# A change to a kernel

A Trainium2 kernel in raw Bass. Each change is traced through the code before it is run; then its result is given, and at the end why.

## The inputs

From the reference program:

~~~python
kernel_name = 'mk_flamingo_gated_d4_seqx_r4_6a131f'
~~~

The reference program's inputs, by name, type and shape:

~~~text
x: float32 [16, 256, 256]
ctx_1024: float32 [16, 256, 256]
mask_BxS2_bk1: bool [16, 256]
g_xattn: float32 [4]
g_ffn: float32 [4]
L0_xattn_Wq: float32 [256, 256]
L0_xattn_Wk: float32 [256, 256]
L0_xattn_Wv: float32 [256, 256]
L0_xattn_Wo: float32 [256, 256]
L0_xattn_lambda_q1: float32 [8]
L0_xattn_lambda_k1: float32 [8]
L0_xattn_lambda_q2: float32 [8]
L0_xattn_lambda_k2: float32 [8]
L0_xattn_subln_w: float32 [16]
L0_ffn_cn_w1: float32 [256, 256]
L0_ffn_cn_b1: float32 [256]
L0_ffn_cn_w2: float32 [256, 128]
L0_ffn_cn_b2: float32 [128]
L0_ffn_cn_w3: float32 [128, 64]
L0_ffn_cn_b3: float32 [64]
L0_ffn_cn_w4: float32 [64, 1]
L0_ffn_cn_b4: float32 [1]
L0_ffn_gc_w1: float32 [256, 128]
L0_ffn_gc_b1: float32 [128]
L0_ffn_gc_w2: float32 [128, 64]
L0_ffn_gc_b2: float32 [64]
L0_ffn_gc_w3: float32 [64, 1]
L0_ffn_gc_b3: float32 [1]
L0_ffn_adaptive_range: float32 [1]
L1_xattn_Wq: float32 [256, 512]
L1_xattn_Wkv: float32 [256, 1024]
L1_xattn_Wo: float32 [512, 256]
L1_xattn_ln_x_g: float32 [256]
L1_xattn_ln_x_b: float32 [256]
L1_xattn_ln_l_g: float32 [256]
L1_xattn_ln_l_b: float32 [256]
L1_xattn_ln_o_g: float32 [256]
L1_xattn_ln_o_b: float32 [256]
L1_ffn_router_w: float32 [256, 8]
L1_ffn_router_b: float32 [8]
L1_ffn_routed_w1: float32 [8, 256, 128]
L1_ffn_routed_w3: float32 [8, 256, 128]
L1_ffn_routed_w2: float32 [8, 128, 256]
L1_ffn_shared_w1: float32 [2, 256, 128]
L1_ffn_shared_w3: float32 [2, 256, 128]
L1_ffn_shared_w2: float32 [2, 128, 256]
L2_xattn_Wq: float32 [256, 256]
L2_xattn_bq: float32 [256]
L2_xattn_Wk: float32 [256, 256]
L2_xattn_bk: float32 [256]
L2_xattn_Wv: float32 [256, 256]
L2_xattn_bv: float32 [256]
L2_xattn_Wo: float32 [256, 256]
L2_xattn_bo: float32 [256]
L2_ffn_q_w: float32 [256, 256]
L2_ffn_q_b: float32 [256]
L2_ffn_k_w: float32 [256, 128]
L2_ffn_k_b: float32 [128]
L2_ffn_v_w: float32 [256, 128]
L2_ffn_v_b: float32 [128]
L2_ffn_o_w: float32 [256, 256]
L2_ffn_o_b: float32 [256]
L2_ffn_router_w: float32 [256, 8]
L2_ffn_router_b: float32 [8]
L2_ffn_w1: float32 [8, 256, 512]
L2_ffn_b1: float32 [8, 512]
L2_ffn_w2: float32 [8, 512, 256]
L2_ffn_b2: float32 [8, 256]
L3_xattn_Wq: float32 [256, 256]
L3_xattn_bq: float32 [256]
L3_xattn_Wk: float32 [256, 256]
L3_xattn_bk: float32 [256]
L3_xattn_Wv: float32 [256, 256]
L3_xattn_bv: float32 [256]
L3_ffn_w1: float32 [1024, 256]
L3_ffn_b1: float32 [1024]
L3_ffn_w2: float32 [256, 1024]
L3_ffn_b2: float32 [256]
~~~

## The kernel

This version passes the check below. Parts that the changes do not touch are left out, as marked.

~~~python
from contextlib import ExitStack
import numpy as np
import concourse.bass as bass
from concourse import mybir
P = 128
BATCH, T, D = 16, 256, 256
SLOTS = 2
PASSES = BATCH // SLOTS
TT = T // P
FC = D // P
EPS = 1e-5
LAMBDA_INIT = 0.8 - 0.6 * float(np.exp(-0.3 * 12))
L1_HEADS, L1_DIM = 8, 64
L1_KEYS = 2 * T
KT = L1_KEYS // P
MOE1, MOE1_ROUTED, MOE1_COLS = 10, 8, 2 * 128 + 2 * 128 + 256
MOE2, MOE2_COLS = 8, 2 * 512 + 4 * 256
STREAM_COLS = 2 * MOE2_COLS
RING1, RING2 = STREAM_COLS // MOE1_COLS, 2
EXPS = 2
RSQRT_MAGIC = float(0x5F3759DF)
MASKED = 3.0e38
# ... lines 23 to 32 left out
U8 = mybir.dt.uint8
RESIDENT = [
    ("l0_wq", 512), ("l0_wk", 512), ("l0_wv", 512), ("l0_wo", 512),
# ... lines 36 to 42 stand in the diff
    ("l2_bo", 256), ("ones8", 1), ("ones16", 1),
# ... lines 44 to 52 stand in the diff
    def __init__(self, name, heads, dim, v_of, group):
        self.name, self.heads, self.dim, self.v_of = name, heads, dim, v_of
        self.rows = group
# ... lines 56 to 70 left out
L1 = HeadPlan("l1", L1_HEADS, L1_DIM, lambda h: h, 0)
# ... lines 72 to 75 left out
SIGNALS = {
    "s_ctxT": ("ctxT",), "s_xt": ("l0.ln", "f0.ln", "l1.cln", "l1.ln", "f1.ln", "l2.ln", "f2.ln", "l3.ln", "f3.ln"), "s_ms": ("l0.norm",),
    "s_xb": ("l2.bias",), "s_vinit": ("l0.init", "l1.init", "l2.init", "f2.init", "l3.init"),
    "s_xnT": ("l0.xT", "f0.xT", "f1.xT", "l2.xT", "f2.xT", "l3.xT", "f3.xT"),
# ... lines 80 to 82 left out
    "s_mT": ("l1.shift", "l3.shift"), "s_P": ("l0.exp", "l1.exp", "l2.exp", "f2.exp"), "s_P3": ("l3.exp",),
    "s_pv": ("l0.pv", "l1.pv", "l2.pv", "f2.pv"), "s_back": ("l0.back", "l1.back", "l2.back", "f2.back"),
    "s_o": ("l0.norm",), "s_aT": ("l0.oT", "l1.oT", "l2.oT", "f2.oT"),
# ... lines 86 to 92 stand in the diff
}
READ = {
    "ctxT": "s_ctxT", **{n: "s_xnT" for n in SIGNALS["s_xnT"]}, **{n: "s_lo" for n in SIGNALS["s_lo"]},
# ... lines 96 to 98 left out
    **{n: "s_aT" for n in SIGNALS["s_aT"]}, **{n: "s_xadd" for n in SIGNALS["s_xadd"]}, "f0.g1": "s_g", "f0.g2": "s_g", "f0.g3": "s_g",
    "f0.h1": "s_hid", "f0.h2": "s_hid", "f0.h3": "s_hid", "f0.t": "s_tht", "f0.cT": "s_cT", "l1.cT": "s_kvT", "l1.xT": "s_kvT",
# ... lines 101 to 104 left out
def steps_of(s, *names):
    return [(n.split(":")[0], s, int(n.split(":")[1]) if ":" in n else 0) for n in names]
def scores(plan, s):
    n = plan.name
    return [(n + ".max", s, u) for u in range(plan.units)] + [(n + ".shift", s, c) for c in range(plan.shifts)]
def values(plan, s):
    n, steps, backs = plan.name, [], 0
    for u in range(plan.units + 1):
        if u < plan.units:
            steps.append((n + ".exp", s, u))
        if u:
            steps.append((n + ".pv", s, u - 1))
        if u > 1 and (u - 1) // plan.units_per_item // 4 > backs:
            steps.append((n + ".back", s, backs))
            backs += 1
    return steps + [(n + ".back", s, k) for k in range(backs, plan.backs)]
def experts(n, s, count):
    return [(f"{n}.{what}", s, e) for e in range(count) for what in ("up", "down")]
def slot_steps(s):
    cycles = [(f"f0.{n}", s, c) for c in (1, 2) for n in ("cT", "h1", "h2", "h3", "t", "turn")]
    return (
# ... lines 126 to 132 stand in the diff
                   "f2.q", "f2.qs:0", "f2.qs:1") + scores(F2, s) + values(F2, s)
        + steps_of(s, "l3.init", "f2.oT", "f2.mla", "f2.xs", "f2.lg", "f2.gate", "f2.cTr", "f2.b2") + experts("f2", s, MOE2)
        + steps_of(s, "l3.ln", "l3.xT", "l3.q", "l3.max", "l3.shift", "l3.exp", "l3.pv", "f3.ln", "f3.xT", "f3.h:0", "f3.h:1",
                   "f3.out"))
def context_steps(s):
    lists = [
        steps_of(s, "l0.init", "ctxT", "l0.k", "l0.v", "l0.ks:0", "l0.ks:1"),
        steps_of(s, "l1.cln", "l1.cT", "l1.kc", "l1.vc"),
# ... lines 141 to 160 left out
COUNT = {sem: numbered(steps_named(*names)) for sem, names in SIGNALS.items()}
# ... lines 162 to 166 left out
BEFORE = {"l1": L0, "l2": L1, "f2": L2, "l3": F2}
def build(nc, x_in, ctx_in, mask_in, resident_in, stage_in, moe1_in, moe2_in, out):
    with ExitStack() as ctx:
        def sb(name, shape, dt=F32):
            return ctx.enter_context(nc.sbuf_tensor(name, shape, dt))
        def sem(name):
# ... lines 173 to 179 stand in the diff
            return W_[name].rearrange("p (k n) -> p k n", k=k)
        sel8q, sel8k, sel16q, sel16k = (sb(n, [P, 2, P], F32R) for n in ("sel8q", "sel8k", "sel16q", "sel16k"))
        sel1 = sb("sel1", [P, L1_HEADS, P], BF16)
        sel3 = sb("sel3b", [P, P], BF16)
        w2q = sb("w2q", [P, 8, D], FP8)
        tg = sb("tg", [P, 8])
        nlam = sb("nlam", [P, 4])
# ... lines 187 to 197 stand in the diff
        tmp = sb("tmp", [P, 512])
        stats = sb("stats", [P, TT, 6])
        mv = sb("mv", [P, TT, 2])
        ve = sb("ve", [P, 32])
        rs = sb("rs", [P, 32])
        nt = sb("nt", [P, 32])
        rc = sb("rc", [P, 32])
# ... lines 205 to 227 stand in the diff
            ob.append(sb(f"ob{s}", [P, 1024]))
            ob_hi.append(over(f"ob_hi{s}", [P, 4, T]))
            oth.append(sb(f"oth{s}", [P, 4, T]))
            oth_lo.append(over(f"oth_lo{s}", [P, 4, T]))
        mx = per_slot("mx", [P, TT, 32])
        mT = per_slot("mT", [P, T], BF16)
        gate = per_slot("gate", [P, TT, 8])
        rms = per_slot("rms", [P, 32])
# ... lines 236 to 241 left out
        s_res = sem("s_res")
        s_raw = [sem("s_raw0"), sem("s_raw1")]
        s_split_hi = sem("s_split_hi")
        s_split_lo = sem("s_split_lo")
        s_kept = [sem("s_kept0"), sem("s_kept1")]
        s_stage = sem("s_stage")
        s_setup = sem("s_setup")
        s_setup_act = sem("s_setup_act")
# ... lines 250 to 256 stand in the diff
            return S[name], COUNT[name][step, s, u]
        def full(eng, step, s, u=0):
            eng.wait_ge(S["s_wfull"], UNIT[step, s, u])
            return wbank[(UNIT[step, s, u] - 1) % 3]
        def by_heads(plan, s):
            return va[s][:, 0:1024].rearrange("p (k h d) -> p k h d", k=TT, h=16)
        def by_heads1(s):
            return va[s][:, :].rearrange("p (k h d) -> p k h d", k=KT, h=L1_HEADS)
        def tokens(buf, chunks=FC):
            return buf[:, 0:TT * chunks * P].rearrange("p (t c) -> p t c", t=TT)
        def spread_views(plan, buf, w, j):
            c = plan.shifts
# ... lines 269 to 274 stand in the diff
                    w[:, 512:768].rearrange("p (k n) -> p k n", k=1))
        def expert2(e):
            cols = slice(e % RING2 * MOE2_COLS, (e % RING2 + 1) * MOE2_COLS)
            return ksp[e % RING2][:, :, :].rearrange("p a t -> p (a t)"), stream_lo[:, cols]
        def split_buffers(e):
            i = e % 2
            return (va[i][:, 0:MOE2_COLS], ksp[i][:, :, :].rearrange("p a t -> p (a t)"), qsp[i][:, :, :].rearrange("p a t -> p (a t)"))
# ... lines 282 to 288 left out
        def _(pe):
# ... lines 290 to 296 left out
            def filled(mm):
                mm.then_inc(S["s_wfull"], 1)
# ... lines 299 to 319 left out
            def spread_attention(plan, what, s, u):
                st = plan.name
                if what in ("k", "q"):
# ... lines 323 to 325 left out
                    else:
                        pe.wait_ge(*after("s_xnT", st + ".xT", s))
# ... lines 328 to 360 left out
                elif what == "exp":
# ... lines 362 to 364 left out
                    for kt in range(TT):
                        for a in range(2):
                            c, b = plan.place(2 * u + a)
                            mm = pe.matmul(w[:, a * 512 + kt * T:a * 512 + (kt + 1) * T],
                                           ksp[s][b:b + plan.rows, c, kt * P:(kt + 1) * P],
                                           qsp[s][b:b + plan.rows, c, :], start=True, stop=True)
                    filled(mm)
# ... lines 372 to 377 stand in the diff
                        pe.wait_ge(*after("s_xt", "l1.ln", s))
                    filled(transpose_features(w, qz[s][:, 0:2, :] if what == "cT" else xt[s]))
                elif what == "q":
                    pe.wait_ge(*after("s_kvT", "l1.xT", s))
                    filled(by_features(take("l1.q", s), mat("l1_wq", FC), kvT[s][:, :, T:2 * T], 0, 4))
                elif what in ("kc", "kl"):
                    o = 0 if what == "kc" else T
                    if what == "kc":
                        pe.wait_ge(*after("s_kvT", "l1.cT", s))
                    filled(by_features(take("l1." + what, s), mat("l1_wkv", FC), kvT[s][:, :, o:o + T], 0, 4))
                elif what in ("vc", "vl"):
                    w = take("l1." + what, s)
                    wv = mat("l1_wkv", FC)[:, :, 512:1024]
                    o = 0 if what == "vc" else T
                    filled(by_tokens(w, kvT[s][:, :, o:o + T], wv, 512, FC))
                elif what == "max":
                    w = take("l1.max", s, u)
                    if u == 0:
                        pe.wait_ge(*after("s_qz", "l1.q", s))
# ... lines 397 to 405 stand in the diff
                    pe.wait_ge(*after("s_mp", "l1.shift", s))
                    filled(transpose_tokens(w, 1, lambda tt, j: mp1[:, tt, :]))
                elif what == "exp":
                    w = take("l1.exp", s, u)
                    if u == 0:
# ... lines 411 to 419 stand in the diff
                st = plan.name
                n = COUNT["s_P"][st + ".exp", s, u] - 1
                i = ITEM[st + ".pv", s, u - u % plan.units_per_item] - 1
                if plan.item_starts(u) and i >= 2:
                    pe.wait_ge(S["s_oT"], i - 1)
                if u == 0:
                    if plan is L1:
                        pe.wait_ge(*after("s_v1", "l1.vc", s))
                    pe.wait_ge(*(after("s_v1", "l1.vl", s) if plan is L1 else after("s_v", st + ".v", s)))
# ... lines 429 to 466 left out
            def ffn_0(what, s, c):
                w = take("f0." + what, s, c)
                if what == "g1":
                    pe.wait_ge(*after("s_gm", "f0.mean", s))
# ... lines 471 to 473 left out
                elif what == "g2":
                    pe.wait_ge(*after("s_g", "f0.g1", s))
                    mm = pe.matmul(w[0:64, 0:1], W_["gc_w2"], gsm[s][:, 2:3], start=True, stop=True)
                elif what == "g3":
                    pe.wait_ge(*after("s_gw", "f0.g3", s))
                    mm = pe.matmul(w[:, 0:1], qz[s][0:64, 4, 0:P], W_["gc_w3"][0:64, :], start=True, stop=True)
                elif what == "cT":
                    pe.wait_ge(*after("s_cur", "f0.turn", s, c - 1))
                    mm = transpose_features(w, tokens(ob[s]) if c == 1 else xt[s])
                elif what == "h1":
                    pe.wait_ge(*(after("s_cT", "f0.cT", s, c) if c else after("s_xnT", "f0.xT", s)))
                    mm = by_features(w, mat("cn_w1", FC), xnT[s], 0, 2)
                elif what == "h2":
                    pe.wait_ge(*after("s_hid", "f0.h1", s, c))
                    mm = by_features(w, mat("cn_w2", FC), oth[s], 0, 1)
                elif what == "h3":
                    pe.wait_ge(*after("s_hid", "f0.h2", s, c))
                    mm = pe.matmul(w[0:64, 0:T], W_["cn_w3"], oth[s][:, 2, :], start=True, stop=True)
                elif what == "t":
                    pe.wait_ge(*after("s_hid", "f0.h3", s, c))
# ... lines 494 to 497 left out
            def ffn_1(what, s, e):
                w1, w3, w2 = expert1(e)
                w = take("f1." + what, s, e)
                if what == "lg":
                    pe.wait_ge(*after("s_xnT", "f1.xT", s))
# ... lines 503 to 510 left out
            def ffn_2(what, s, e):
# ... lines 512 to 529 left out
                elif what == "up":
                    pe.wait_ge(S[f"s_moe2_{e % RING2}"], 32 * (e // RING2 + 1))
# ... lines 532 to 548 left out
            def layer_3(what, s):
# ... lines 550 to 554 left out
                elif what == "q":
                    pe.wait_ge(*after("s_xnT", "l3.xT", s))
# ... lines 557 to 564 left out
                elif what == "exp":
                    pe.wait_ge(*after("s_mT", "l3.shift", s))
                    for kt in range(TT):
                        o = w[:, kt * T:(kt + 1) * T]
                        for k in range(FC):
                            pe.matmul(o, qz[s][:, 2 + k, kt * P:(kt + 1) * P], qz[s][:, k, :], start=(k == 0), stop=False)
# ... lines 571 to 574 left out
                    v3 = va[s][:, 0:TT * (D + 1)].rearrange("p (k n) -> p k n", k=TT)
                    mm = by_tokens(w, oth[s][:, 0:2, :], v3, D + 1, TT, stride=512)
                filled(mm)
# ... lines 578 to 583 stand in the diff
                    pe.wait_ge(*after("s_hq", "f3.h", s, 1))
                    hq = ob[s][:, 0:512].bitcast(FP8).rearrange("p (m t) -> p m t", m=8)
                    filled(by_tokens(w, hq, w2q, D, 8))
            pe.wait_ge(s_res, 16)
            pe.wait_ge(s_setup, 1)
            with pe.Fori(0, PASSES) as it:
                for step, s, u in SCHEDULE:
# ... lines 591 to 597 left out
                    elif what == "xT" and stage != "l1":
                        w = take(step, s)
                        pe.wait_ge(*after("s_xt", stage + ".ln", s))
# ... lines 601 to 623 left out
        def _(act):
            act.wait_ge(s_res, 16)
# ... lines 626 to 629 left out
            for e in range(MOE2):
                raw, hi, _ = split_buffers(e)
# ... lines 632 to 634 left out
                act.activation(hi, raw, ACT.Copy).then_inc(s_split_hi, 1)
            for n in range(2):
                act.wait_ge(s_kept[n], 32 * (MOE2 // 2))
            act.wait_ge(s_setup, 3)
            def evac(out_ap, in_ap, sig):
                act.activation(out_ap, in_ap, ACT.Copy).then_inc(S[sig], 1)
            def chunks_of(w, n=FC):
                return w[:, 0:n * T].rearrange("p (c t) -> p c t", c=n)
# ... lines 643 to 672 left out
            def exps(plan, s, u):
# ... lines 674 to 677 left out
                scale = {"l0": 8 ** -0.5, "l1": 1.0 / L1_DIM, "l2": 0.25, "f2": 8 ** -0.5}[plan.name]
                act.activation(pt[:, n % EXPS, :], w[:, :], ACT.Exp, scale=scale).then_inc(S["s_P"], 1)
# ... lines 680 to 687 left out
            with act.Fori(0, PASSES) as it:
                for step, s, u in SCHEDULE:
# ... lines 690 to 711 left out
                    elif step == "f0.g3":
                        act.wait_ge(*after("s_g", "f0.g2", s))
                        act.activation(qz[s][0:64, 4, 0:P], onesf[0:64, :], ACT.Copy, scale=gsm[s][0:64, 3:4]).then_inc(S["s_gw"], 1)
                        w = full(act, step, s)
                        act.activation(gsm[s][:, 4:5], w[:, 0:1], ACT.Tanh, scale=0.5, bias=halfb[:, 1:2]).then_inc(S["s_g"], 1)
# ... lines 717 to 729 left out
                    elif step in ("l1.cT", "l1.xT"):
                        o, g, b = (0, "lnx_g", "lnx_b") if what == "cT" else (T, "lnl_g", "lnl_b")
                        w = full(act, step, s)
                        if what == "cT":
                            full(act, "l0.out", s)
                        for c in range(FC):
                            h = act.activation(kvT[s][:, c, o:o + T], w[:, c * T:(c + 1) * T], ACT.Identity,
                                               scale=W_[g][:, c:c + 1], bias=W_[b][:, c:c + 1])
# ... lines 738 to 749 stand in the diff
                        o = 0 if what == "vc" else TT
                        evac(by_heads1(s)[:, o:o + TT, :, 0:L1_DIM], w[:, :].rearrange("p (k h d) -> p k h d", k=TT, h=L1_HEADS), "s_v1")
                    elif step == "f1.gate":
                        act.wait_ge(*after("s_top", "f1.lg", s))
                        act.activation(gsm[s][:, 4:6], gsm[s][:, 2:4], ACT.Tanh, scale=0.5).then_inc(S["s_act"], 1)
# ... lines 755 to 767 left out
                    elif step in ("l3.q", "l3.k"):
                        o = 0 if what == "q" else 2
                        biased(qz[s][:, o:o + 2, :], full(act, step, s), W_["l3_b" + what], FC).then_inc(S["s_qk3"], 1)
# ... lines 771 to 779 left out
        def _(dve):
            chain = [0]
            def link(ins):
                chain[0] += 1
                ins.then_inc(S["s_dve"], 1)
                dve.wait_ge(S["s_dve"], chain[0])
# ... lines 786 to 802 left out
            def normalise(dst, src, twice=False):
# ... lines 804 to 807 left out
                if twice:
                    once = rc[:, 0:TT]
# ... lines 810 to 824 left out
            def spread_attention(plan, what, s, u):
# ... lines 826 to 851 left out
                elif what == "shift":
                    if u == 0:
# ... lines 854 to 861 left out
                        dve.tensor_tensor(g[:, :, :, aug + 1], hb, m, ALU.subtract).then_inc(S["s_mp"], 1)
                    w = full(dve, st + ".shift", s, u)
                    q = qsp[s][:, 4 * u:4 * u + 4, :]
                    dve.tensor_tensor(q, q.bitcast(F32), w[:, :].rearrange("p (c t) -> p c t", t=T), ALU.add).then_inc(S["s_qaug"], 1)
            def turn_maxima(step, s, heads, at):
# ... lines 867 to 869 left out
                dve.tensor_tensor(mp1[:, :, at + heads:at + 2 * heads], hb, m, ALU.subtract).then_inc(S["s_mp"], 1)
                w = full(dve, step, s)
                dve.tensor_copy(mT[s][:, :], w[:, 0:T]).then_inc(S["s_mT"], 1)
            def back(plan, s, k):
# ... lines 874 to 886 left out
                if plan is L0:
                    odd = rc[:, 0:32].rearrange("p (n two) -> p n two", two=2)[:, :, 1]
# ... lines 889 to 905 left out
            def turn0(s, cyc):
# ... lines 907 to 910 left out
                if cyc == 0:
                    dve.wait_ge(*after("s_g", "f0.g3", s))
                    link(dve.tensor_scalar(g[:, 5:6], g[:, 4:5], 0.7, None, ALU.mult))
                else:
                    dve.wait_ge(*after("s_cur", "f0.turn", s, cyc - 1))
                dve.wait_ge(*after("s_tht", "f0.t", s, cyc))
# ... lines 917 to 946 left out
            def gate1(s):
                g = gsm[s]
                at = g[:, 60:64]
# ... lines 950 to 960 left out
            def gate2(s):
                g = gsm[s]
                at, ex = g[:, 60:64], g[:, 16:32].rearrange("p (t n) -> p t n", t=TT)
                second = g[:, 32:48].rearrange("p (t n) -> p t n", t=TT)
# ... lines 965 to 971 left out
                link(dve.tensor_tensor(gate[s][:, :, :], gate[s][:, :, :], second, ALU.add))
                link(dve.tensor_tensor(gate[s][:, :, :], gate[s][:, :, :], ex, ALU.mult))
                link(dve.tensor_reduce(g[:, 4:6], gate[s][:, :, :], AX_X, ALU.add))
                link(dve.tensor_scalar(g[:, 4:6], g[:, 4:6], 1e-8, None, ALU.add))
                link(dve.reciprocal(g[:, 6:8], g[:, 4:6]))
                link(dve.tensor_scalar(g[:, 6:8], g[:, 6:8], tg[:, 6:7], 0.3, ALU.mult, ALU.mult))
                signal(dve.tensor_tensor(gate[s][:, :, :], gate[s][:, :, :], g[:, 6:8].unsqueeze(2).to_broadcast([P, TT, 8]), ALU.mult),
# ... lines 979 to 985 stand in the diff
            setup_chain = sem("s_setup_dve")
            count = [0]
            def once(ins):
                count[0] += 1
                ins.then_inc(setup_chain, 1)
                dve.wait_ge(setup_chain, count[0])
            lam = W_["lam"].rearrange("p (n d) -> p n d", n=4)
# ... lines 993 to 998 stand in the diff
            once(dve.tensor_copy(sel3[:, :], W_["sel3"]))
            once(dve.tensor_copy(b2h, W_["f3_b2"]))
            once(dve.tensor_copy(b2q, b2h))
            dve.wait_ge(s_stage, 16)
            sg = stream
            for j, t in enumerate((sel8q, sel8k, sel16q, sel16k)):
                once(dve.tensor_copy(t[:, :, :], sg[:, 256 * j:256 * j + 256].rearrange("p (a b) -> p a b", a=2)))
            once(dve.tensor_copy(sel1[:, :, :], sg[:, 1024:2048].rearrange("p (a b) -> p a b", a=8)))
# ... lines 1007 to 1015 left out
            dve.tensor_scalar(nlam[:, 0:1], nlam[:, 0:1], LAMBDA_INIT, None, ALU.subtract).then_inc(s_setup, 1)
            dve.wait_ge(s_setup, 3)
            for e in range(MOE2):
# ... lines 1019 to 1022 left out
                dve.tensor_tensor(lo, raw, hi.bitcast(F32), ALU.subtract).then_inc(s_split_lo, 1)
            with dve.Fori(0, PASSES) as it:
                for step, s, u in SCHEDULE:
                    stage, what = step.split(".") if "." in step else (step, "")
# ... lines 1027 to 1033 stand in the diff
                    elif what == "back":
                        back(PLANS[stage], s, u)
                    elif step == "l0.norm":
# ... lines 1037 to 1039 left out
                        link(dve.tensor_reduce(ve[:, :], y, AX_X, ALU.add))
                        link(dve.tensor_scalar(ve[:, :], ve[:, :], 1.0 / 16, EPS, ALU.mult, ALU.add))
# ... lines 1042 to 1045 left out
                    elif step == "f0.mean":
                        dve.wait_ge(*after("s_xnT", "f0.xT", s))
                        link(dve.tensor_reduce(gsm[s][:, 0:2], xnT[s][:, :, :], AX_X, ALU.add))
                        dve.tensor_scalar(gsm[s][:, 0:2], gsm[s][:, 0:2], 1.0 / T, None, ALU.mult).then_inc(S["s_gm"], 1)
                    elif step == "f0.turn":
                        turn0(s, u)
                    elif step == "f0.add":
                        dve.wait_ge(*after("s_cur", "f0.turn", s, 2))
                        link(dve.scalar_tensor_tensor(x[s][:, :, :], tokens(ob[s]), tg[:, 4:5], x[s][:, :, :], ALU.mult, ALU.add))
                    elif step == "l1.cln":
# ... lines 1056 to 1061 stand in the diff
                           .then_inc(S["s_mx"], 1)
                    elif step == "l1.shift":
                        dve.wait_ge(*after("s_mx", "l1.max", s, L1.units - 1))
                        turn_maxima(step, s, L1_HEADS, 0)
                    elif step == "l1.out":
                        out1(s)
                    elif step == "f1.lg":
                        g = gsm[s]
                        top = top_two(step, s, g[:, 16:32].rearrange("p (t n) -> p t n", t=TT), "r1_b")
                        dve.tensor_tensor(g[:, 2:4], top[:, :, 0], top[:, :, 1], ALU.subtract).then_inc(S["s_top"], 1)
# ... lines 1072 to 1085 left out
                    elif step == "f2.lg":
                        lg = gsm[s][:, 0:16].rearrange("p (t n) -> p t n", t=TT)
                        top = top_two(step, s, lg, "r2_b")
                        dve.tensor_tensor(lg, lg, top[:, :, 0:1].to_broadcast([P, TT, 8]), ALU.subtract).then_inc(S["s_top"], 1)
# ... lines 1090 to 1100 left out
                    elif step == "f2.up":
                        dve.wait_ge(*after("s_gelu2", step, s, u))
                        link(dve.tensor_copy(ob_hi[s][:, :, :], oth[s][:, :, :]))
                        dve.tensor_tensor(oth_lo[s][:, :, :], oth[s][:, :, :], ob_hi[s][:, :, :].bitcast(F32), ALU.subtract).then_inc(S["s_up2"], 1)
                    elif step == "f2.down":
                        add_to_x(step, s, u, lambda tt: gate[s][:, tt, u:u + 1])
                    elif step == "l3.v":
# ... lines 1108 to 1110 left out
                        dve.tensor_tensor(v3[:, :, 0:D], w[:, 0:512].rearrange("p (t c) -> p t c", t=TT),
                                          W_["l3_bv"].unsqueeze(1).to_broadcast([P, TT, D]), ALU.add).then_inc(S["s_v3"], 1)
# ... lines 1113 to 1132 left out
        def _(pool):
            chain = [0]
            def link(ins):
                chain[0] += 1
                ins.then_inc(S["s_pool"], 1)
                pool.wait_ge(S["s_pool"], chain[0])
# ... lines 1139 to 1152 left out
            pool.wait_ge(s_split_lo, MOE2)
            with pool.Fori(0, PASSES) as it:
                for step, s, u in SCHEDULE:
# ... lines 1156 to 1163 left out
                    elif step == "l2.bias":
                        pool.wait_ge(*after("s_xt", "l2.ln", s))
                        pool.tensor_tensor(x[s][:, :, :], x[s][:, :, :], l2bo.unsqueeze(1).to_broadcast([P, TT, D]), ALU.add)\
                            .then_inc(S["s_xb"], 1)
# ... lines 1168 to 1174 stand in the diff
                    hi, lo = split_buffers(e)[1:]
                    sp.wait_ge(s_split_lo, e - 1)
                    sp.dma_start(split[e - 2, 0], hi.bitcast(F32)).then_inc(s_kept[e % 2], 16)
                    sp.dma_start(split[e - 2, 1], lo.bitcast(F32)).then_inc(s_kept[e % 2], 16)
                sp.dma_start(split_buffers(e)[0], moe2_in[e]).then_inc(s_raw[e % 2], 16)
            for e in (MOE2 - 2, MOE2 - 1):
                hi, lo = split_buffers(e)[1:]
                sp.wait_ge(s_split_lo, e + 1)
                sp.dma_start(split[e, 0], hi.bitcast(F32)).then_inc(s_kept[e % 2], 16)
                sp.dma_start(split[e, 1], lo.bitcast(F32)).then_inc(s_kept[e % 2], 16)
            for n in range(2):
                sp.wait_ge(s_kept[n], 32 * (MOE2 // 2))
            sp.wait_ge(s_res, 16)
            sp.wait_ge(s_setup, 1)
            sp.sem_inc(s_out, 16 * SLOTS)
            with sp.Fori(0, PASSES) as it:
                def element(ap, s):
                    return ap[bass.ds(it * SLOTS + s, 1)]
                def used(step, e):
                    full(sp, step, 0, e)
# ... lines 1195 to 1200 stand in the diff
                    sp.dma_start(x[s][:, :, :], element(x_in, s).rearrange("o (t p) c -> p (o t) c", p=P)).then_inc(s_x[s], 16)
                    sp.dma_start(mrow[s][:, :], element(mask_in, s)).then_inc(s_x[s], 16)
                for e in range(MOE1):
# ... lines 1204 to 1209 stand in the diff
                    if e >= RING2:
                        used("f2.down", e - RING2)
                    else:
                        used("f1.down", max(f for f in range(MOE1) if f % RING1 * MOE1_COLS < (n + 1) * MOE2_COLS
                                            and (f % RING1 + 1) * MOE1_COLS > n * MOE2_COLS))
                    hi, lo = expert2(e)
                    sp.dma_start(lo.bitcast(F32), split[e, 1]).then_inc(S[f"s_moe2_{n}"], 16)
# ... lines 1217 to 1222 stand in the diff
                sp.wait_ge(s_pass_end, 4)
                for q in (*S.values(), s_pass_end):
                    sp.sem_clear(q)
                sp.sem_inc(s_go, 1)
            sp.wait_ge(s_out, 16 * SLOTS)
def _columns(w):
    k = w.shape[0] // P
# ... lines 1230 to 1245 left out
def _resident(a):
    f2q = a["L2_ffn_q_w"].reshape(D, 16, 16)[:, :, 0:8].reshape(D, P)
    f2qb = a["L2_ffn_q_b"].reshape(16, 16)[:, 0:8].reshape(P)
    half = np.zeros((P, 2), np.float32)
# ... lines 1250 to 1290 left out
    for rows, dim in ((32, 8), (64, 16)):
# ... lines 1292 to 1302 left out
def kernel(**inputs):
# ... lines 1304 to 1313 left out
    for name, v in arrays.items():
        v = np.ascontiguousarray(v)
        feed[f"in_{name}_dram"] = v
        args.append(nc.dram_tensor(f"in_{name}_dram", v.shape, _mybir.dt.from_np(v.dtype), kind="ExternalInput").ap())
    args.append(nc.dram_tensor("out_0_dram", (BATCH, T, D), F32, kind="ExternalOutput").ap())
# ... lines 1319 to 1321 left out
~~~

## The check

Each version is built for the chip and then run in the instruction-level simulator with its race detector on. The run must end, and the outputs must be finite and agree with the reference within bounds. A version can fail by a data race, a semaphore race, a deadlock, NaN or inf, wrong values, a read of memory that it has not written, or a refusal by the build. The simulator fills memory that was never written with NaN and refuses most reads of bytes that still belong to an earlier tile. The race detector takes semaphore waits and drains, with what follows from them, as order. Queue order serves between TensorE's matmuls and transposes, except in the row-tile case below; on another engine it does not order a compute instruction's write after an earlier compute instruction's read, whatever the distance. It also counts as data races, when nothing orders them, two engines on one PSUM bank and 32-partition quadrant, reads included; two matmuls from different row tiles of one tiling mode into one bank and quadrant; and two Pool instructions in which different Q7 cores both read or both write the same 16 partitions, the cores being counted from each operand's start partition. A wait on an engine's compute instruction covers its earlier compute instructions. Most reads of SBUF or PSUM bytes last written under another tensor's name are refused, padding included.

## Change 1, to the kernel above

~~~diff
--- before.py
+++ after.py
@@ -36,7 +36,7 @@
     ("ident", 128), ("g_x", 4), ("g_f", 4), ("lam", 32), ("subln", 16),
     ("cn_w1", 512), ("cn_w2", 256), ("cn_w3", 64), ("cn_w4", 1), ("gc_w1", 256), ("gc_w2", 64), ("gc_w3", 1),
     ("cn_b1", 2), ("cn_b2", 1), ("cn_b3", 1), ("cn_b4", 1), ("gc_b1", 1), ("gc_b2", 1), ("gc_b3", 1), ("range", 1),
-    ("l1_wq", 1024), ("l1_wkv", 2048), ("l1_wo", 1024), ("lnx_g", 2), ("lnx_b", 2), ("lnl_g", 2), ("lnl_b", 2),
+    ("lnx_g", 2), ("lnx_b", 2), ("lnl_g", 2), ("lnl_b", 2),
     ("lno_g", 256), ("lno_b", 256), ("half", 2), ("sel3", 128),
     ("r1_w", 16), ("r1_b", 8), ("iota8", 8),
     ("l2_wq", 512), ("l2_wk", 512), ("l2_wv", 512), ("l2_wo", 512), ("l2_bq", 2), ("l2_bk", 2), ("l2_bv", 256),
@@ -44,9 +44,13 @@
     ("f2_q", 256), ("f2_k", 256), ("f2_v", 256), ("f2_o", 256), ("f2_qb", 1), ("f2_kb", 1), ("f2_vb", 128),
     ("f2_ob", 2), ("r2_w", 16), ("r2_b", 8), ("f2_b1", 32), ("f2_b2", 256),
     ("l3_wq", 512), ("l3_wk", 512), ("l3_wv", 512), ("l3_bq", 2), ("l3_bk", 2), ("l3_bv", 256),
-    ("f3_w1", 2048), ("f3_b1", 8), ("f3_b2", 256),
+    ("f3_b1", 8), ("f3_b2", 256),
 ]
+LATE = [("l1_wkv", 2048), ("l1_wq", 1024), ("l1_wo", 1024)]
+LAST = [("f3_w1", 2048)]
 RESIDENT_COLS = sum(n for _, n in RESIDENT)
+LATE_COLS = sum(n for _, n in LATE)
+RESIDENT = RESIDENT + LATE + LAST
 STAGE = [("sel8q", 256), ("sel8k", 256), ("sel16q", 256), ("sel16k", 256), ("sel1", 1024), ("f3_w2", 2048)]
 STAGE_COLS = sum(n for _, n in STAGE)
 class HeadPlan:
@@ -86,7 +90,7 @@
     "s_xadd": ("l0.out", "l1.out", "f1.down", "l2.out", "f2.down", "f2.b2", "l3.pv", "f3.out"),
     "s_gm": ("f0.mean",), "s_gw": ("f0.g3",), "s_g": ("f0.g1", "f0.g2", "f0.g3"), "s_hid": ("f0.h1", "f0.h2", "f0.h3"),
     "s_tht": ("f0.t",), "s_cur": ("f0.turn",), "s_cT": ("f0.cT",),
-    "s_kvT": ("l1.cT", "l1.xT"), "s_qz": ("l1.q",), "s_k1": ("l1.kc", "l1.kl"), "s_v1": ("l1.vc", "l1.vl"),
+    "s_kvT": ("l1.cT", "l1.xT"), "s_qhi": ("l1.q",), "s_k1hi": ("l1.kc", "l1.kl"), "s_qz": ("l1.q",), "s_k1": ("l1.kc", "l1.kl"), "s_v1": ("l1.vc", "l1.vl"),
     "s_lg": ("f1.lg", "f2.lg"), "s_top": ("f1.lg", "f2.lg"), "s_act": ("f1.gate", "f2.gate"), "s_silu": ("f1.up",),
     "s_up1": ("f1.up",), "s_gelu2": ("f2.up",), "s_up2": ("f2.up",), "s_xs": ("f2.xs",), "s_gt": ("f2.gate",), "s_cTr": ("f2.cTr",), "s_mla": ("f2.mla",),
     "s_qk3": ("l3.k", "l3.q"), "s_v3": ("l3.v",), "s_hq": ("f3.h",), "s_xfin": ("f3.out",),
@@ -126,7 +130,7 @@
         steps_of(s, "l0.ln", "l0.xT", "l0.q", "l0.qs:0", "l0.qs:1") + scores(L0, s) + values(L0, s)
         + steps_of(s, "l1.init", "l0.norm", "l0.oT", "l0.out", "f0.ln", "f0.xT", "f0.mean", "f0.h1:0", "f0.g1", "f0.h2:0", "f0.g2",
                    "f0.h3:0", "f0.g3", "f0.t:0", "f0.turn:0") + cycles
-        + steps_of(s, "f0.add", "l1.ln", "l1.xT", "l1.q", "l1.kl", "l1.vl") + scores(L1, s) + values(L1, s)
+        + steps_of(s, "f0.add", "l1.ln", "l1.xT", "l1.kl", "l1.vl", "l1.q") + scores(L1, s) + values(L1, s)
         + steps_of(s, "l2.init", "l1.oT", "l1.out", "f1.ln", "f1.xT", "f1.lg", "f1.gate") + experts("f1", s, MOE1)
         + steps_of(s, "l2.ln", "l2.xT", "l2.bias", "l2.q", "l2.qs:0", "l2.qs:1") + scores(L2, s) + values(L2, s)
         + steps_of(s, "f2.init", "l2.oT", "l2.out", "f2.ln", "f2.xT", "f2.hs", "f2.k", "f2.v", "f2.ks:0", "f2.ks:1",
@@ -173,7 +177,7 @@
             return ctx.enter_context(nc.semaphore(name))
         res = sb("res", [P, RESIDENT_COLS])
         at, W_ = 0, {}
-        for name, n in RESIDENT:
+        for name, n in RESIDENT[:-len(LATE + LAST)]:
             W_[name] = res[:, at:at + n]
             at += n
         def mat(name, k):
@@ -187,11 +191,17 @@
         subw = sb("subw", [P, 16])
         halfb = sb("halfb", [P, 2])
         onesf = sb("onesf", [P, P])
-        ones_row = sb("ones_row", [1, T], BF16)
+        first_row = sb("first_row", [P, T], BF16)
         def over(name, shape):
             return nc.alloc_sbuf_tensor_at(name, shape, F32R, offset=nc.sbuf_base - int(np.prod(shape[1:])) * 4)
         stream = sb("stream", [P, STREAM_COLS])
         stream_lo = over("stream_lo", [P, STREAM_COLS])
+        W_["f3_w1"] = stream[:, 0:2048]
+        late, at = {}, 0
+        for name, n in LATE:
+            W_[name] = stream[:, at:at + n]
+            late[name] = (at, at + n)
+            at += n
         pt = sb("pt", [P, EXPS, 1024])
         mp = sb("mp", [P, TT, 1024])
         mp1 = sb("mp1", [P, TT, P])
@@ -205,23 +215,24 @@
         hib = sb("hib", [P, TT, 32], BF16)
         def per_slot(name, shape, dt=F32):
             return [sb(f"{name}{s}", shape, dt) for s in range(SLOTS)]
-        def shared(name, shape, dt, name2, shape2):
+        def shared(name, shape, dt, name2, shape2, dt2=F32):
             first, second = [], []
             for s in range(SLOTS):
                 first.append(sb(f"{name}{s}", shape, dt))
                 n = int(np.prod(shape[1:])) * 4
-                second.append(nc.alloc_sbuf_tensor_at(f"{name2}{s}", shape2, F32, offset=nc.sbuf_base - n))
+                second.append(nc.alloc_sbuf_tensor_at(f"{name2}{s}", shape2, dt2, offset=nc.sbuf_base - n))
             return first, second
         x = per_slot("x", [P, TT, D])
         cx = per_slot("cx", [P, TT, D])
         mrow = per_slot("mrow", [1, T], U8)
-        maskb = per_slot("maskb", [1, T], BF16)
+        maskb = per_slot("maskb", [P, T], BF16)
         ctxT = per_slot("ctxT", [P, FC, T])
         xnT = per_slot("xnT", [P, FC, T])
         xt = per_slot("xt", [P, TT, D])
         hl, kvT = shared("hl", [P, 2, 512], F32R, "kvT", [P, 2, 512])
         qsp, qz = shared("qsp", [P, 8, T], F32R, "qz", [P, L1_HEADS, T])
-        ksp, k1 = shared("ksp", [P, 8, T], F32R, "k1", [P, 4, L1_KEYS])
+        k1, ksp = shared("k1", [P, L1_HEADS, L1_KEYS], F32R, "ksp", [P, 8, T], F32R)
+        qodd = per_slot("qodd", [P, 4, T], F32R)
         va = per_slot("va", [P, KT * L1_HEADS * (L1_DIM + 1)])
         ob, ob_hi, oth, oth_lo = [], [], [], []
         for s in range(SLOTS):
@@ -250,7 +261,7 @@
         s_pass_end = sem("s_pass_end")
         s_go = sem("s_go")
         s_out = sem("s_out")
-        S = {n: sem(n) for n in (*COUNT, "s_wfull", "s_dve", "s_pool", "s_x0", "s_x1", "s_cx0", "s_cx1",
+        S = {n: sem(n) for n in (*COUNT, "s_l1w", "s_f3w", "s_wfull", "s_dve", "s_pool", "s_x0", "s_x1", "s_cx0", "s_cx1",
                                  *(f"s_moe1_{n}" for n in range(RING1)), *(f"s_moe2_{n}" for n in range(RING2)))}
         s_x, s_cx = [S["s_x0"], S["s_x1"]], [S["s_cx0"], S["s_cx1"]]
         def after(name, step, s, u=0):
@@ -269,6 +280,14 @@
             to = buf[:, 0:4 * c, :].rearrange("p (c j b) t -> p c j b t", c=c, j=2)[:, :, j]
             frm = w[:, :].rearrange("p (b c t) -> p c b t", b=2, c=2)[:, 0:c]
             return to, frm
+        def q_low(s, h):
+            if h % 2 == 0:
+                return hl[s][:, :, :].rearrange("p a b -> p (a b)").rearrange("p (c t) -> p c t", t=T)[:, h // 2, :]
+            return qodd[s][:, h // 2, :]
+        def q_lows(s, odd):
+            if odd:
+                return qodd[s][:, :, :]
+            return hl[s][:, :, :].rearrange("p a b -> p (a b)").rearrange("p (c t) -> p c t", t=T)
         def expert1(e):
             w = stream[:, e % RING1 * MOE1_COLS:(e % RING1 + 1) * MOE1_COLS]
             return (w[:, 0:256].rearrange("p (k n) -> p k n", k=FC), w[:, 256:512].rearrange("p (k n) -> p k n", k=FC),
@@ -372,6 +391,7 @@
             def attention1(what, s, u):
                 if what in ("cT", "xT"):
                     w = take("l1." + what, s)
+                    pe.wait_ge(S["s_l1w"], 16)
                     if what == "cT":
                         pe.wait_ge(*after("s_xt", "l1.cln", s))
                     else:
@@ -397,9 +417,10 @@
                         pe.wait_ge(*after("s_k1", "l1.kc", s))
                         pe.wait_ge(*after("s_k1", "l1.kl", s))
                     for tt in range(TT):
-                        pe.matmul(w[:, tt * 512:(tt + 1) * 512], qz[s][:, u, tt * P:(tt + 1) * P],
-                                  k1[s][:, u // 2, :], start=True, stop=False)
-                        mm = pe.matmul(w[:, tt * 512:tt * 512 + T], ones_row[:, 0:P], maskb[s][:, :], start=False, stop=True)
+                        for n, q in enumerate((qsp[s][:, u, :], q_low(s, u))):
+                            pe.matmul(w[:, tt * 512:(tt + 1) * 512], q[:, tt * P:(tt + 1) * P], k1[s][:, u, :],
+                                      start=(n == 0), stop=False)
+                        mm = pe.matmul(w[:, tt * 512:tt * 512 + T], first_row[:, 0:P], maskb[s][:, :], start=False, stop=True)
                     filled(mm)
                 elif what == "shift":
                     w = take("l1.shift", s)
@@ -411,9 +432,10 @@
                         pe.wait_ge(*after("s_mT", "l1.shift", s))
                     for kt in range(KT):
                         o = w[:, kt * T:(kt + 1) * T]
-                        pe.matmul(o, k1[s][:, u // 2, kt * P:(kt + 1) * P], qz[s][:, u, :], start=True, stop=False)
+                        for n, q in enumerate((qsp[s][:, u, :], q_low(s, u))):
+                            pe.matmul(o, k1[s][:, u, kt * P:(kt + 1) * P], q, start=(n == 0), stop=False)
                         if kt < TT:
-                            pe.matmul(o, maskb[s][:, kt * P:(kt + 1) * P], ones_row[:, :], start=False, stop=False)
+                            pe.matmul(o, maskb[s][:, kt * P:(kt + 1) * P], first_row[:, :], start=False, stop=False)
                         mm = pe.matmul(o, sel1[:, u, :], mT[s][:, :], start=False, stop=True)
                     filled(mm)
             def values_by_exps(plan, s, u):
@@ -578,6 +600,7 @@
             def ffn_3(what, s, c):
                 w = take("f3." + what, s, c)
                 if what == "h":
+                    pe.wait_ge(S["s_f3w"], 16)
                     pe.wait_ge(*after("s_xnT", "f3.xT", s))
                     filled(by_features(w, mat("f3_w1", FC), xnT[s], 4 * c, 4))
                 else:
@@ -738,12 +761,18 @@
                         h.then_inc(S["s_kvT"], 1)
                     elif step == "l1.q":
                         w = full(act, step, s)
-                        for half in range(2):
-                            h = act.activation(qz[s][:, half::2, :], chunks_of(w, 4), ACT.Copy, scale=W_["half"][:, half:half + 1])
-                        h.then_inc(S["s_qz"], 1)
+                        for odd in range(2):
+                            for rows in range(2):
+                                h = act.activation(qsp[s][64 * rows:64 * rows + 64, odd::2, :],
+                                                   chunks_of(w, 4)[64 * odd:64 * odd + 64], ACT.Copy)
+                        h.then_inc(S["s_qhi"], 1)
                     elif step in ("l1.kc", "l1.kl"):
                         o = 0 if what == "kc" else T
-                        evac(k1[s][:, :, o:o + T], chunks_of(full(act, step, s), 4), "s_k1")
+                        w = full(act, step, s)
+                        for odd in range(2):
+                            r = slice(64 * odd, 64 * odd + 64)
+                            h = act.activation(k1[s][r, odd::2, o:o + T], chunks_of(w, 4)[r], ACT.Copy)
+                        h.then_inc(S["s_k1hi"], 1)
                     elif step in ("l1.vc", "l1.vl"):
                         w = full(act, step, s)
                         act.wait_ge(*after("s_vinit", "l1.init", s))
@@ -979,7 +1008,10 @@
                        "s_gt", "f2.gate", s)
             dve.wait_ge(s_res, 16)
             dve.memset(onesf[:, :], 1.0)
-            dve.memset(ones_row[:, :], 1.0)
+            dve.memset(first_row[:, :], 0.0)
+            for s in range(SLOTS):
+                dve.memset(maskb[s][:, :], 0.0)
+                dve.memset(qodd[s][:, :, :].bitcast(F32), 0.0)
             dve.memset(mp[:, :, :], 0.0)
             dve.memset(mp1[:, :, :], 0.0)
             dve.memset(nt[:, :], 0.0)
@@ -993,6 +1025,7 @@
             for j in range(2):
                 once(dve.tensor_tensor(tmp[:, 8 * j:8 * j + 8], lam[:, 2 * j, :], lam[:, 2 * j + 1, :], ALU.mult))
                 once(dve.tensor_reduce(nlam[:, j:j + 1], tmp[:, 8 * j:8 * j + 8], AX_X, ALU.add))
+            once(dve.memset(first_row[0:1, :], 1.0))
             once(dve.tensor_scalar(subw[:, :], W_["subln"], 1.0 - LAMBDA_INIT, None, ALU.mult))
             once(dve.tensor_scalar(halfb[:, 0:1], W_["cn_b4"], 0.5, None, ALU.mult))
             once(dve.tensor_scalar(halfb[:, 1:2], W_["gc_b3"], 0.5, None, ALU.mult))
@@ -1027,7 +1060,7 @@
                     if what == "ln":
                         if stage == "l0":
                             dve.wait_ge(s_x[s], 32)
-                            dve.tensor_scalar(maskb[s][:, :], mrow[s][:, :], 1.0, MASKED, ALU.subtract, ALU.mult)
+                            dve.tensor_scalar(maskb[s][0:1, :], mrow[s][:, :], 1.0, MASKED, ALU.subtract, ALU.mult)
                         signal(normalise(xt[s], x[s], stage == "l1"), "s_xt", step, s)
                     elif step in ("l2.v", "f2.v") or stage in ("l0", "l2", "f2") and what in ("k", "q", "max", "shift"):
                         spread_attention(PLANS[stage], what, s, u)
@@ -1056,6 +1089,23 @@
                         dve.wait_ge(s_cx[s], 16)
                         full(dve, "l0.exp", s, L0.units - 1)
                         signal(normalise(qz[s], cx[s]), "s_xt", step, s)
+                    elif step == "l1.q":
+                        w = full(dve, step, s)[:, :].rearrange("p (c t) -> p c t", t=T)
+                        full(dve, "l1.vc", s)
+                        dve.memset(q_lows(s, 0)[64:128].bitcast(F32), 0.0)
+                        dve.wait_ge(*after("s_qhi", step, s))
+                        for odd in range(2):
+                            r = slice(64 * odd, 64 * odd + 64)
+                            h = dve.tensor_tensor(q_lows(s, odd)[r], w[r], qsp[s][r, odd::2, :].bitcast(F32), ALU.subtract)
+                        h.then_inc(S["s_qz"], 1)
+                    elif step in ("l1.kc", "l1.kl"):
+                        o = 0 if what == "kc" else T
+                        w = full(dve, step, s)[:, :].rearrange("p (c t) -> p c t", t=T)
+                        dve.wait_ge(*after("s_k1hi", step, s))
+                        for odd in range(2):
+                            r, other = slice(64 * odd, 64 * odd + 64), slice(64 - 64 * odd, 128 - 64 * odd)
+                            h = dve.tensor_tensor(k1[s][other, odd::2, o:o + T], w[r], k1[s][r, odd::2, o:o + T].bitcast(F32), ALU.subtract)
+                        h.then_inc(S["s_k1"], 1)
                     elif step == "l1.max":
                         w = full(dve, step, s, u)
                         dve.tensor_reduce(mx[s][:, :, u], w[:, :].rearrange("p (t k) -> p t k", t=TT), AX_X, ALU.max)\
@@ -1168,7 +1218,7 @@
                 pass_end(pool, it)
         @block.sync
         def _(sp):
-            sp.dma_start(res[:, :], resident_in).then_inc(s_res, 16)
+            sp.dma_start(res[:, :], resident_in[:, 0:RESIDENT_COLS]).then_inc(s_res, 16)
             sp.dma_start(stream[:, :], stage_in).then_inc(s_stage, 16)
             for e in range(MOE2):
                 if e >= 2:
@@ -1195,6 +1245,7 @@
                     full(sp, step, 1, e)
                 for s in range(SLOTS):
                     sp.dma_start(cx[s][:, :, :], element(ctx_in, s).rearrange("o (t p) c -> p (o t) c", p=P)).then_inc(s_cx[s], 16)
+                sp.dma_start(stream[:, :], resident_in[:, RESIDENT_COLS:RESIDENT_COLS + LATE_COLS]).then_inc(S["s_l1w"], 16)
                 sp.wait_ge(s_out, 16 * SLOTS)
                 sp.sem_clear(s_out)
                 for s in range(SLOTS):
@@ -1204,6 +1255,11 @@
                     n = e % RING1
                     if e >= RING1:
                         used("f1.down", e - RING1)
+                    else:
+                        for name, steps in (("l1_wkv", ("l1.kc", "l1.vc", "l1.kl", "l1.vl")), ("l1_wq", ("l1.q",)), ("l1_wo", ("l1.out",))):
+                            if n * MOE1_COLS < late[name][1] and (n + 1) * MOE1_COLS > late[name][0]:
+                                for step in steps:
+                                    used(step, 0)
                     sp.dma_start(stream[:, n * MOE1_COLS:(n + 1) * MOE1_COLS], moe1_in[e]).then_inc(S[f"s_moe1_{n}"], 16)
                 for e in range(MOE2):
                     n = e % RING2
@@ -1217,6 +1273,10 @@
                     if e < RING2:
                         full(sp, "f2.exp", e, F2.units - 1)
                     sp.dma_start(hi.bitcast(F32), split[e, 0]).then_inc(S[f"s_moe2_{n}"], 16)
+                for e in range(MOE2 - RING2, MOE2):
+                    if e % RING2 == 0:
+                        used("f2.down", e)
+                sp.dma_start(stream[:, 0:2048], resident_in[:, RESIDENT_COLS + LATE_COLS:]).then_inc(S["s_f3w"], 16)
                 for s in range(SLOTS):
                     sp.wait_ge(*after("s_xfin", "f3.out", s))
                     sp.dma_start(element(out, s).rearrange("o (t p) c -> p (o t) c", p=P), x[s][:, :, :]).then_inc(s_out, 16)
~~~

### Trace

1. The diff, hunk by hunk.
 - RESIDENT: l1_wkv, l1_wq, l1_wo (4096 columns) and f3_w1 (2048) leave `res` for LATE and LAST.
 - SIGNALS: new `s_qhi` and `s_k1hi`. `l1.q` moves after `l1.vl`.
 - `first_row` [P,T] and `maskb` [P,T] replace one-row tiles.
 - `stream` (4096 columns) hosts LATE at (0,2048), (2048,3072), (3072,4096), and f3_w1 at 0:2048.
 - `shared` gains dt2. `k1` becomes [P,8,512] F32R and `ksp` is overlaid on it. `qodd` is new.
 - New semaphores `s_l1w`, `s_f3w`. New q_low views over `hl` and `qodd`.
 - PE: waits on both semaphores; split hi/lo matmuls in `l1.max` and `l1.exp`.
 - ACT: `l1.q` and `l1.kc/kl` write high parts. DVE: low parts, setup memsets.
 - SP: `resident_in` loads in three pieces, ring waits.

2. Space. `res` loses 6144 columns, 24576 bytes. `first_row` and `maskb` were already reserved on all partitions. `k1` is 8*512*4 = 16384 bytes per slot against 8192 for the old `ksp` allocation, so +16384 over two slots. `qodd` is 4*256*4 = 4096 per slot, +8192. Net: 24576 against 24576, zero growth. Space closes.

3. The overlay offset. `second` uses `nc.sbuf_base - n`, with n = prod(shape[1:])*4 for the first shape. For k1/ksp n = 16384, so `ksp` starts at the start of `k1` and covers its first 8192 bytes. Both are F32R, `ksp` through dt2. The pair hl/kvT is unchanged, 4096 bytes each.

4. Are the names a refusal risk? `hl` and `kvT` share bytes; q_low for even heads lives in `hl`, which is written after `kvT` dies. `qsp` and `qz` share bytes, as `ksp` and `k1` do. Each read must follow a write under its own name.
 - `hl` for `l1`: [P,2,512] viewed as [P,4,256]. DVE memsets partitions 64:128 of all four chunks, then writes rows 0:64 (`odd=0`, r = 0:64) for all four. Full coverage.
 - `qodd`: setup zeroes it; rows 64:128 are written at each `l1.q`, rows 0:64 stay zero. Nothing else printed writes it.

5. Head layout. Projection `w` has four chunks; chunk c holds head 2c in rows 0:64 and head 2c+1 in rows 64:128. ACT `l1.q` writes qsp rows 0:64 and 64:128 of heads odd::2 from source rows 64*odd. So q_hi is duplicated on both halves. For k1, head 2c has hi in rows 0:64 and lo in 64:128; odd heads the reverse. First matmul: q_hi*(k_hi + k_lo). Second: even heads use q_lo in rows 0:64 against k_hi, zero below; odd heads use `qodd` rows 64:128 against k_hi in rows 64:128. The algebra gives three of the four split products. The scale becomes 1/L1_DIM or not? The scale line is printed and unchanged: `"l1": 1.0 / L1_DIM`. The old "half" scale was `W_["half"][:, half]`, a per-row selector (its construction is left out, `half = np.zeros((P, 2)`), and separated heads by masking; its values are presumably ones. That is consistent with masking.

6. Mask matmul. `first_row[:, 0:P]` has row 0 equal to 1 and zeros elsewhere; maskb has row 0 the mask and zeros below. K=128 contraction yields the mask, since finite times zero is zero. MASKED is 3e38, finite in BF16 (largest about 3.39e38). Only row 0 is rewritten per pass. Is `first_row[0:1]` memset ordered after the whole memset? The two DVE writes have several `once` waits between them; a wait on an engine's later compute instruction covers its earlier compute instructions. That closes it.

7. The setup memset of maskb against the first `maskb[s][0:1]` write on the same engine: `once` waits cover it. Reads by PE follow `s_res` and `s_setup`, which is raised after them. The `qodd` memset through `.bitcast(F32)` is likewise covered.

8. F32R producer rules. k1 hi is written by ACT into F32R, lo by DVE into F32R outputs; qsp and hl are F32R. The memsets go through a F32 bitcast, as zeros. The matmul in `l1.max` mixes F32R operands with a BF16 accumulation into the same group; the group already mixed BF16 with F32. Could a builder demand that an F32R operand be written as F32R? The memset of `q_lows(s,0)[64:128].bitcast(F32)` and the `qodd` memset write F32, and PE reads F32R. The base feeds PE `ksp` from `sp.dma_start(hi.bitcast(F32), split...)` and the check accepts that, so these two memsets are likely legal.

9. Partition shifts. ACT reads `w` rows 64:128 and writes SBUF rows 0:64. Each operand has its own start partition. In DVE `l1.kc`: `k1[other]` output, `w[r]` in PSUM, `k1[r]` in SBUF. Only one SBUF input and one PSUM input, so the two-SBUF-inputs hazard does not arise; the held rule only delays.

10. PSUM: ACT and DVE both read the `l1.q` and `l1.kc` bank. DVE waits on `s_qhi` (`s_k1hi`) before its tensor_tensor; `full` before that only waits. ACT's reads are earlier, and the increment is on the last. The memset of hl touches only SBUF. PE's reuse of the bank must wait for DVE's read: `take` uses READ, left out in lines 96 to 104. READ["l1.q"] as `s_qz` and "l1.kc" as `s_k1` would cover both readers, since these are now incremented by DVE. The names `s_qz` and `s_k1` kept their SIGNALS entries, which fits.

11. `l1.q` hazards. hl memset by DVE overwrites kvT columns: `full(dve,"l1.vc",s)` and `full(dve, step, s)`, the latter for `l1.q`. With `l1.q` now last in its list, PE finished `l1.kl` and `l1.vl` before `l1.q`. But `kc`, `vc` sit in context_steps; `vc` is waited and `kc` precedes it. kvT readers close. ACT writes kvT before PE reads, so transitively ordered. ACT `l1.q` writes qsp over `qz`, which holds `cln` output read by the PE `l1.cT`; that is earlier than `l1.q` on PE, and ACT waits full `l1.q`. `qz` bytes from `f0.g3` (`qz[0:64,4]`) are read by the g3 matmul, earlier too.

12. k1 against ksp of L0: ACT `l1.kc` writes k1 over ksp, read by L0 `exp` matmuls. `l1.cln` waits `full(dve,"l0.exp",s,last)`, then signals `s_xt`; PE `l1.cT` follows, and ACT `l1.kc` waits its fill. Ordered. `hl` readers of L0: ACT `l1.cT` does `full(act,"l0.out",s)`; closes. L2 `ksp` writes over k1 need L1's `exp` matmuls done; L2 steps follow `l1.out`, whose chain passes through them. L1's qsp and hl follow the same chain. k1 is now 16 KiB, and its upper half overlaps nothing else.

13. The setup use: `split_buffers` uses `ksp[i]` and `va`, `qsp`. `sp.dma_start(stream[:, :], resident_in…)` at loop start overwrites the stage data in `stream`. Are its readers done? SP waits `s_setup >= 1` and `s_kept`. The stage copies (sel8q, sel1, and `f3_w2` to w2q in lines 1007 to 1015) precede `s_setup`'s increment on DVE; whether another engine reads `sg` is in left-out lines. The `s_kept` waits follow every `s_split_lo`, which DVE raises after `dve.wait_ge(s_setup, 3)`, so all three setup parts are done.

14. Does `stream_lo` matter? It aliases `stream` under another name, F32R. f2 experts' lo goes into `stream_lo`; then `f3_w1` is written under `stream` and read under `stream`; next pass LATE is written under `stream`. Write names match: LATE by DMA to `stream`, moe1 to `stream`, moe2 to `stream_lo`, f3 to `stream`.

15. Ring waits in pass order. moe1 e<5 (RING1 = 4096//768 = 5): slots cover 0:768 … 3072:3840. n=0,1: wkv; n=2 (1536:2304): wkv and wq; n=3 (2304:3072): wq; since 3072 > 3072 is false, not wo; n=4: wo. Columns 3840:4096 of wo are untouched by moe1, and moe2 n=1 (2048:4096) comes after f1.down. `used` waits full for slots 0 and 1. `by_tokens` with wo is `l1.out`; closes.

16. Deadlock question: SP waits `used("l1.kc",0)` before moe1; those need only `s_l1w`, x and cx, which are issued earlier. SP waits `s_out` at the loop start, signalled before. f3 load: `for e in (6,7): if e % 2 == 0: used("f2.down", 6)`, freeing stream columns 0:2048. Slot n=0 covers exactly 0:2048. PE slot interleaving: `used` covers both slots. Expert 7 uses 2048:4096, no overlap.
 Next pass load of the whole `stream` follows the pass end, where all engines meet (`s_pass_end`, 4) and `s_f3w` is cleared among S.values(). The clear of `s_l1w` follows PE's waits.

17. Who waits on `s_l1w`? PE in `cT`/`xT`, before any l1 weight matmul. In context_steps `l1.cT` precedes `l1.kc`. `l1.out` follows. The clear: every increment by DMA is waited by PE before PE's pass end. `mat` rearranges F32 `stream` views; dtype unchanged from `res`.

18. DVE step dispatch: `l1.q`, `l1.kc`, `l1.kl` are inserted after the test `stage in ("l0","l2","f2") and what in ("k","q",…)`, which does not match l1. Does the DVE low write to k1 race with ACT's next write? `kc` covers 0:256 and `kl` 256:512, disjoint. Does qsp's lone read by DVE precede L2's ACT rewrite? `s_qz` gates PE's max, and PE's later work. All closed.

19. `l1.q` after `l1.vl`: PE `l1.max` waits `s_qz` and both `s_k1`. `l1.q` waits `s_kvT` for xT. DVE hl memset waits its fill, so `kl`/`vl` reads are done. `l1.init` fits unchanged.

20. Weighing: no fault follows from the printed lines. The riskiest access is the DVE memset of `hl` over kvT, closed by `w = full(dve, step, s)` with `l1.q` last among kvT's readers. Left-out READ lines and the builder's view of mixed F32R and BF16 groups remain. The forecast is a pass.

Verdict before the run: it passes the check (chance of passing: 72 in 100).

### Result

The version failed with a data race.

~~~text
RaceCondition: Single-core race (core 0)
WRITE(kvT0_50) without proper synchronization with prior op READ(kvT0_50) which is PE instruction #665, but this WRITE is only synchronized with PE instructions through #664.
Prior Instruction I-975 :  PE Matmult wait:S[s_v1]>=2 out=[dt.float32@w1_set:[[1024, 128], [1, 256]]] in=[dt.float32@kvT0_50_set+256:[[1024, 128], [1, 256]], dt.float32@stream_set:[[4096, 128], [1, 128]]] start_tensor_calc=True stop_tensor_calc=False tile_size=(128, 128) tile_position=(0, 0) 
Current Instruction I-4077 : ACT Activation wait:S[s_wfull]>=127 out=[dt.float32@kvT0_50_set+256:[[1024, 128], [1, 256]]] in=[dt.float32@w0_set:[[1024, 128], [1, 256]], dt.float32@res_set+3401:[[10171, 128], [1, 1]], dt.float32@res_set+3399:[[10171, 128], [1, 1]], 0] func=ActivationFunctionType.Identity 
~~~

## Trying a fix

The message sets PE #665, a matmul reading `kvT0_50` at +256 with `stream` columns 0:128, against an ACT write there that is ordered only after PE #664. The read is the first matmul of `l1.kl` for slot 0: offset T, weights at the head of `l1_wkv`. The write is ACT's `l1.xT`, waiting for `s_wfull` 127, likely the fill of #664. In `attention1` only "q" waits for `s_kvT` of `l1.xT`; "kc" waits for `l1.cT` and "kl" for neither. Queue order behind `l1.q` used to protect `kl` and `vl`. The line that now lists "l1.kl", "l1.vl", "l1.q" removed it. The repair must make `kl` wait for `l1.xT`; `vl` follows it. Restoring the order would leave `hl` zeroed over `kvT` before `kl` and `vl` read it.

~~~diff
--- before.py
+++ after.py
@@ -403,6 +403,5 @@
                 elif what in ("kc", "kl"):
                     o = 0 if what == "kc" else T
-                    if what == "kc":
-                        pe.wait_ge(*after("s_kvT", "l1.cT", s))
+                    pe.wait_ge(*after("s_kvT", "l1.cT" if what == "kc" else "l1.xT", s))
                     filled(by_features(take("l1." + what, s), mat("l1_wkv", FC), kvT[s][:, :, o:o + T], 0, 4))
                 elif what in ("vc", "vl"):
~~~

PE now starts `l1.kl` only after ACT has written both chunks of `l1.xT`, and `l1.vl` follows in the same queue. ACT needs only the earlier `l1.xT` fill, so the wait adds no cycle. The wait in "q" stays. What may still show is hidden behind this race: the left-out `READ` lines for banks with two readers, or the values of the split products. A pass is more likely than not. Chance of passing: 80 in 100.

The patched version passed the check.

The run confirms that the missing `l1.xT` wait was the race; the patched version was not run on a chip. The patch cures it and keeps the whole change. `kl` can no longer overlap ACT's `l1.xT` write. The wait in "q" is now redundant, since `kl` waits for the same `l1.xT` count earlier on PE's queue.

## Why change 1 failed

A read on one engine of data that another writes must be ordered after the write, by a wait ahead of the read on its own queue or by what follows from such waits. The Trainium skill's architecture page gives the rule: engines run independently and are ordered only by semaphores. Before the change, the wait inside `l1.q` came ahead of `kl` and `vl` on PE's queue and covered both. A chip would be harmed, since `kl` can multiply stale bytes (not run).

The trace in hindsight. Step 11 went wrong with "ACT writes kvT before PE reads, so transitively ordered". It looked at who overwrites `kvT` later and did not ask which PE wait orders `l1.kl` after `l1.xT`.

Step 19 wrote "`l1.q` waits `s_kvT` for xT" and closed the move. It considered what the later `l1.q` gains and omitted what `kl` and `vl` lose. Step 20's "no fault follows from the printed lines" was false, and the riskiest access it named, the `hl` memset over `kvT`, was not the fault.

The printed PE branches and the new order of steps were enough to see that `kl` had lost the wait inside `l1.q` and had none of its own.

To carry over. When a schedule step moves later on an engine's queue, list the waits inside it and check that each step now ahead of it, reading the same produced buffer, has its own wait on that producer, follows a step that has one, or is ordered after the producer through another wait.
